# Final batch of the slot-dispatch stage: low-part subtractions handed from GpSimd to VectorE, with their semaphore and the last-window orders of TensorE, VectorE and GpSimd

A Trainium2 kernel in raw Bass, reviewed for correctness before it was run.

## The reference

~~~python
import numpy as np
import jax
import jax.numpy as jnp
def _softmax(x, axis=-1):
    return jax.nn.softmax(x, axis=axis)
def _gelu(x):
    return jax.nn.gelu(x, approximate=True)
def _silu(x):
    return jax.nn.silu(x)
def _sigmoid(x):
    return jax.nn.sigmoid(x)
def _layernorm(x, axis=-1, eps=1e-05):
    m = jnp.mean(x, axis=axis, keepdims=True)
    v = jnp.var(x, axis=axis, keepdims=True)
    return (x - m) / jnp.sqrt(v + eps)
def _scatter_add(tgt, idx, src, axis=0):
    return tgt.at[idx].add(src)
def _segment_sum(src, seg, n):
    return jax.ops.segment_sum(src, seg, n)
kernel_name = 'mk_seq_postln_d1_jaxref_r4_3487b8'
def setup_inputs(seed: int=0):
    np.random.seed(seed)
    _w = jnp.asarray
    def _L0_attn_setup():
        import jax, jax.numpy as jnp
        import numpy as np
        N_HEAD = 16
        LATENT = 32
        def _rotate_half(x):
            xe = x[..., ::2]
            xo = x[..., 1::2]
            return jnp.stack((-xo, xe), axis=-1).reshape(x.shape)
        def _rope_tables(T, latent_dim, dtype):
            inv_freq = 1.0 / 10000.0 ** (jnp.arange(0, latent_dim, 2, dtype=jnp.float32) / latent_dim)
            t = jnp.arange(T, dtype=jnp.float32)
            freqs = jnp.outer(t, inv_freq)
            cos = jnp.repeat(jnp.cos(freqs), 2, axis=-1)[:, :latent_dim]
            sin = jnp.repeat(jnp.sin(freqs), 2, axis=-1)[:, :latent_dim]
            return (cos.astype(dtype), sin.astype(dtype))
        key = jax.random.key(seed)
        ks = jax.random.split(key, 14)
        C = 256
        hd = C // N_HEAD
        L = LATENT
        s = 0.02
        return {'x': jax.random.normal(ks[0], (4, 512, C), jnp.float32), 'c_attn_w': jax.random.normal(ks[1], (3 * C, C), jnp.float32) * s, 'c_attn_b': jnp.zeros((3 * C,), jnp.float32), 'q2l_w': jax.random.normal(ks[2], (L, hd), jnp.float32) * s, 'q2l_b': jnp.zeros((L,), jnp.float32), 'kv2l_w': jax.random.normal(ks[3], (L, hd), jnp.float32) * s, 'kv2l_b': jnp.zeros((L,), jnp.float32), 'l2o_w': jax.random.normal(ks[4], (hd, L), jnp.float32) * s, 'l2o_b': jnp.zeros((hd,), jnp.float32), 'wqk_w': jax.random.normal(ks[5], (L, L), jnp.float32) * s, 'wqk_b': jnp.zeros((L,), jnp.float32), 'cproj_w': jax.random.normal(ks[6], (C, C), jnp.float32) * s, 'cproj_b': jnp.zeros((C,), jnp.float32)}
    _L0_attn_in = _L0_attn_setup()
    def _L0_ffn_setup():
        import jax, jax.numpy as jnp
        import numpy as np
        B, N, D = (4, 1024, 256)
        E, S, F = (16, 64, 512)
        DO = 256
        EPS = 1e-05
        def _layernorm(x, g, b):
            mu = jnp.mean(x, axis=-1, keepdims=True)
            var = jnp.mean(jnp.square(x - mu), axis=-1, keepdims=True)
            return (x - mu) * jax.lax.rsqrt(var + EPS) * g + b
        key = jax.random.key(seed)
        ks = jax.random.split(key, 8)
        d = {'x': jax.random.normal(ks[0], (B, N, D), dtype=jnp.float32), 'norm_g': jnp.ones((D,), jnp.float32), 'norm_b': jnp.zeros((D,), jnp.float32), 'slot_g': jnp.ones((D,), jnp.float32), 'slot_b': jnp.zeros((D,), jnp.float32), 'scale': jnp.ones((1,), jnp.float32), 'slot_embeds': jax.random.normal(ks[1], (E, S, D), jnp.float32) / np.sqrt(D), 'Wg': jax.random.normal(ks[2], (E, D, F), jnp.float32) * np.sqrt(2.0 / (D + F)), 'bg': jnp.zeros((E, F), jnp.float32), 'Wu': jax.random.normal(ks[3], (E, D, F), jnp.float32) * np.sqrt(2.0 / (D + F)), 'bu': jnp.zeros((E, F), jnp.float32), 'Wd': jax.random.normal(ks[4], (E, F, DO), jnp.float32) * np.sqrt(2.0 / (F + DO)), 'bd': jnp.zeros((E, DO), jnp.float32)}
        return d
    _L0_ffn_in = _L0_ffn_setup()
    _d = {'L0_attn_x': _L0_attn_in['x'], 'L0_attn_c_attn_w': _L0_attn_in['c_attn_w'], 'L0_attn_c_attn_b': _L0_attn_in['c_attn_b'], 'L0_attn_q2l_w': _L0_attn_in['q2l_w'], 'L0_attn_q2l_b': _L0_attn_in['q2l_b'], 'L0_attn_kv2l_w': _L0_attn_in['kv2l_w'], 'L0_attn_kv2l_b': _L0_attn_in['kv2l_b'], 'L0_attn_l2o_w': _L0_attn_in['l2o_w'], 'L0_attn_l2o_b': _L0_attn_in['l2o_b'], 'L0_attn_wqk_w': _L0_attn_in['wqk_w'], 'L0_attn_wqk_b': _L0_attn_in['wqk_b'], 'L0_attn_cproj_w': _L0_attn_in['cproj_w'], 'L0_attn_cproj_b': _L0_attn_in['cproj_b'], 'L0_ffn_norm_g': _L0_ffn_in['norm_g'], 'L0_ffn_norm_b': _L0_ffn_in['norm_b'], 'L0_ffn_slot_g': _L0_ffn_in['slot_g'], 'L0_ffn_slot_b': _L0_ffn_in['slot_b'], 'L0_ffn_scale': _L0_ffn_in['scale'], 'L0_ffn_slot_embeds': _L0_ffn_in['slot_embeds'], 'L0_ffn_Wg': _L0_ffn_in['Wg'], 'L0_ffn_bg': _L0_ffn_in['bg'], 'L0_ffn_Wu': _L0_ffn_in['Wu'], 'L0_ffn_bu': _L0_ffn_in['bu'], 'L0_ffn_Wd': _L0_ffn_in['Wd'], 'L0_ffn_bd': _L0_ffn_in['bd']}
    _x0 = _d['L0_attn_x']
    _d['L0_attn_x'] = jax.random.normal(jax.random.fold_in(jax.random.key(seed), 1), (8, 512, 256), dtype=_x0.dtype)
    del _x0
    return _d
def reference(L0_attn_x, L0_attn_c_attn_w, L0_attn_c_attn_b, L0_attn_q2l_w, L0_attn_q2l_b, L0_attn_kv2l_w, L0_attn_kv2l_b, L0_attn_l2o_w, L0_attn_l2o_b, L0_attn_wqk_w, L0_attn_wqk_b, L0_attn_cproj_w, L0_attn_cproj_b, L0_ffn_norm_g, L0_ffn_norm_b, L0_ffn_slot_g, L0_ffn_slot_b, L0_ffn_scale, L0_ffn_slot_embeds, L0_ffn_Wg, L0_ffn_bg, L0_ffn_Wu, L0_ffn_bu, L0_ffn_Wd, L0_ffn_bd):
    def _L0_attn_ref(x, c_attn_w, c_attn_b, q2l_w, q2l_b, kv2l_w, kv2l_b, l2o_w, l2o_b, wqk_w, wqk_b, cproj_w, cproj_b):
        import jax, jax.numpy as jnp
        import numpy as np
        N_HEAD = 16
        LATENT = 32
        def _rotate_half(x):
            xe = x[..., ::2]
            xo = x[..., 1::2]
            return jnp.stack((-xo, xe), axis=-1).reshape(x.shape)
        def _rope_tables(T, latent_dim, dtype):
            inv_freq = 1.0 / 10000.0 ** (jnp.arange(0, latent_dim, 2, dtype=jnp.float32) / latent_dim)
            t = jnp.arange(T, dtype=jnp.float32)
            freqs = jnp.outer(t, inv_freq)
            cos = jnp.repeat(jnp.cos(freqs), 2, axis=-1)[:, :latent_dim]
            sin = jnp.repeat(jnp.sin(freqs), 2, axis=-1)[:, :latent_dim]
            return (cos.astype(dtype), sin.astype(dtype))
        B, T, C = x.shape
        H = N_HEAD
        hd = C // H
        L = q2l_w.shape[0]
        qkv = x @ c_attn_w.T + c_attn_b
        q, k, v = jnp.split(qkv, 3, axis=2)
        def heads(t):
            return t.reshape(B, T, H, hd).transpose(0, 2, 1, 3)
        q, k, v = (heads(q), heads(k), heads(v))
        q_lat = q @ q2l_w.T + q2l_b
        k_lat = k @ kv2l_w.T + kv2l_b
        v_lat = v @ kv2l_w.T + kv2l_b
        cos, sin = _rope_tables(T, L, x.dtype)
        cos = cos[None, None]
        sin = sin[None, None]
        q_lat = q_lat * cos + _rotate_half(q_lat) * sin
        k_lat = k_lat * cos + _rotate_half(k_lat) * sin
        q_for_k = q_lat @ wqk_w.T + wqk_b
        att = jnp.einsum('bhql,bhkl->bhqk', q_for_k, k_lat) * L ** (-0.5)
        causal = jnp.tril(jnp.ones((T, T), dtype=bool))
        att = jnp.where(causal[None, None], att, -jnp.inf)
        att = jax.nn.softmax(att, axis=-1)
        y_lat = jnp.einsum('bhqk,bhkl->bhql', att, v_lat)
        y = y_lat @ l2o_w.T + l2o_b
        y = y.transpose(0, 2, 1, 3).reshape(B, T, C)
        return y @ cproj_w.T + cproj_b
    def _L0_ffn_ref(x, norm_g, norm_b, slot_g, slot_b, scale, slot_embeds, Wg, bg, Wu, bu, Wd, bd):
        import jax, jax.numpy as jnp
        import numpy as np
        B, N, D = (4, 1024, 256)
        E, S, F = (16, 64, 512)
        DO = 256
        EPS = 1e-05
        def _layernorm(x, g, b):
            mu = jnp.mean(x, axis=-1, keepdims=True)
            var = jnp.mean(jnp.square(x - mu), axis=-1, keepdims=True)
            return (x - mu) * jax.lax.rsqrt(var + EPS) * g + b
        x = _layernorm(x, norm_g, norm_b)
        se = _layernorm(slot_embeds, slot_g, slot_b) * scale
        logits = jnp.einsum('bnd,esd->bnes', x, se)
        dispatch = jax.nn.softmax(logits, axis=1)
        combine = jax.nn.softmax(logits.reshape(x.shape[0], x.shape[1], -1), axis=-1)
        slots = jnp.einsum('bnd,bnes->besd', x, dispatch)
        gate = jax.nn.gelu(jnp.einsum('besd,edf->besf', slots, Wg) + bg[None, :, None, :], approximate=False)
        up = jnp.einsum('besd,edf->besf', slots, Wu) + bu[None, :, None, :]
        eout = jnp.einsum('besf,efo->beso', gate * up, Wd) + bd[None, :, None, :]
        eout = eout.reshape(eout.shape[0], -1, eout.shape[-1])
        return jnp.einsum('bns,bso->bno', combine, eout)
    x = L0_attn_x
    x = _layernorm(x + _L0_attn_ref(x, L0_attn_c_attn_w, L0_attn_c_attn_b, L0_attn_q2l_w, L0_attn_q2l_b, L0_attn_kv2l_w, L0_attn_kv2l_b, L0_attn_l2o_w, L0_attn_l2o_b, L0_attn_wqk_w, L0_attn_wqk_b, L0_attn_cproj_w, L0_attn_cproj_b), axis=-1)
    x = _layernorm(x + _L0_ffn_ref(x, L0_ffn_norm_g, L0_ffn_norm_b, L0_ffn_slot_g, L0_ffn_slot_b, L0_ffn_scale, L0_ffn_slot_embeds, L0_ffn_Wg, L0_ffn_bg, L0_ffn_Wu, L0_ffn_bu, L0_ffn_Wd, L0_ffn_bd), axis=-1)
    return x
_drawn_inputs = setup_inputs
def setup_inputs(seed=0):
    import zlib
    import numpy as np
    out = dict(_drawn_inputs(seed))
    spreads = {'L0_attn_c_attn_b': (0.0, 0.8),
     'L0_attn_q2l_b': (0.0, 0.8),
     'L0_attn_kv2l_b': (0.0, 0.8),
     'L0_attn_l2o_b': (0.0, 0.1),
     'L0_attn_wqk_b': (0.0, 0.8),
     'L0_attn_cproj_b': (0.0, 0.1),
     'L0_ffn_norm_g': (1.0, 0.2),
     'L0_ffn_norm_b': (0.0, 0.1),
     'L0_ffn_slot_g': (1.0, 0.2),
     'L0_ffn_slot_b': (0.0, 0.1),
     'L0_ffn_bg': (0.0, 0.1),
     'L0_ffn_bu': (0.0, 0.1),
     'L0_ffn_bd': (0.0, 0.1)}
    factors = {'L0_attn_c_attn_w': 8.0,
     'L0_attn_q2l_w': 8.0,
     'L0_attn_kv2l_w': 8.0,
     'L0_attn_l2o_w': 8.0,
     'L0_attn_wqk_w': 8.0}
    for name, (base, spread) in spreads.items():
        noise = np.random.default_rng([zlib.crc32(name.encode()), seed]).standard_normal(out[name].shape)
        drawn = base * np.exp(spread * noise) if base else spread * noise
        out[name] = jnp.asarray(drawn.astype(out[name].dtype))
    for name, factor in factors.items():
        out[name] = (out[name] * factor).astype(out[name].dtype)
    return out
~~~

## The kernel before

This version passed the check below.

Parts that the change does not touch are left out, as marked.

~~~python
import concourse.bass as bass
from concourse import mybir
B, T, C = 8, 512, 256
H, HD, L = 16, 16, 32
E, S, F, DO = 16, 64, 512, 256
P = 128
GH = P // L
G = H // GH
NT = T // P
NC = C // P
NS = E * S // P
NF = F // P
NP = E // 2
TERMS = 3
KS_ROWS = TERMS * L
EPS = 1e-5
SCALE = float(L) ** -0.5
MASKED = -1e30
RSQRT_MAGIC = 1597463007.0
NEWTON = 3
RING = 3
QUAD = 4
GROUP_SLOTS = 8
SPAN = G * GROUP_SLOTS
MAX_UNITS = ((0, 0, 4), (1, 0, 4), (2, 0, 2), (2, 2, 2), (3, 0, 2), (3, 2, 2))
EXP_UNITS = ((0, 0, 2), (0, 2, 2), (1, 0, 2), (1, 2, 2), (2, 0, 4), (3, 0, 4))
EXP_LAST = (1, 3, 4, 5)
STACK = tuple((n, h) for n in range(TERMS) for h in range(GH))
STACK_SHARES = (STACK[0::2], STACK[1::2])
SHARED_STACKS = 1
ROPE_TURNED = (("sin", 0, 0),)
EARLY_FILLERS = 8
FILLERS = {("lat", 0, 0): 4}
PV_WITH = (1, 1, 3, 3)
UNIT_SLOTS = GROUP_SLOTS / len(MAX_UNITS)
PE_AT = {"lat": -20.25, "wqk": -9.25, "max": 0.0, "neg": 11.0, "exp": 13.25, "v": 14.55, "pv": 15.75, "yT": 28.75, "yTT": 53.5, "cproj": 58.5, "wv": -10.384, "seT": 5.624}
ACT_AT = {"stack": -9.0, "xth": -30.5, "lat": -22.0, "khi": -12.85, "qhi": -9.58, "neg": 9.57, "exp": 11.74, "y": 22.25, "yTT": 52.85, "apply": 76.25, "wlat": -30.402, "senorm": -2.024, "seT": 7, "seh": 9.429}
DVE_AT = {"xtl": -32.0, "blat": -28.9, "kvrows": -28.8, "slotg": -28.781, "shuffle": -21.3, "cos": -17.25, "qlo": -10.0, "max": -3.11, "negmax": 6.05, "v": 11.5, "yT": 26.15, "cproj": 55.1, "ln": 56.75, "wlat": -30.314, "wv": -17.071, "sestat": -23.24, "sescale": -7.5, "sel": 9.985}
POOL_AT = {"sin": -26.06, "add": -23.69, "klo": -21.92, "mask": 2.69, "bias": 42.5}
SP_AT = {"xt": -52.5, "x": 28.5, "stack": -22.15, "store": 83.25}
PE_EARLY = {("lat", 0, 1): -11.099, ("lat", 0, 2): -6.473, ("lat", 0, 3): 2.93, ("wqk", 0, 0): -9.817, ("wqk", 0, 1): -5.784, ("wqk", 0, 2): 5.42, ("v", 0): 14.309}
ACT_EARLY = {("lat", 0, 1): -17.39, ("lat", 0, 2): -6.025, ("lat", 0, 3): 2.059, ("khi", 0, 0): -14.377, ("khi", 0, 1): -5.841, ("khi", 0, 2): 5.453, ("qhi", 0, 0): -13.3, ("qhi", 0, 1): -4.402, ("qhi", 0, 2): 4.692, ("xth", 1): 1.5, ("stack", 0, 0): -6.105}
DVE_EARLY = {("shuffle", 0, 0): -18.709, ("shuffle", 0, 1): -12.839, ("shuffle", 0, 2): -6.098, ("cos", 0, 0): -18.483, ("cos", 0, 1): -8.794, ("cos", 0, 2): 0.11, ("qlo", 0, 0): -11.852, ("qlo", 0, 1): -3.193, ("qlo", 0, 2): 3.507, ("xtl", 1): 0.126, ("v", 0): 11.369}
POOL_EARLY = {("sin", 0, 0): -27.356, ("sin", 0, 1): -14.142, ("sin", 0, 2): -12.276, ("add", 0, 0): -20.727, ("add", 0, 1): -14.137, ("add", 0, 2): -5.746, ("klo", 0, 0): -20.699, ("klo", 0, 1): -12.957, ("klo", 0, 2): -2.743}
SP_EARLY = {("stack", 0, 0): -23.836, ("stack", 0, 1): -10.032, ("stack", 0, 2): -1.655}
def order(at, front=(), last=(), join=(), early={}):
    todo = []
    def add(slot, step):
# ... lines 49 to 73 left out
    for w in range(-2, B):
        for name, ahead, *more in (last if w == B - 1 else front):
            b = ahead if name == "weight" else w + ahead
            if 0 <= b < B:
                left = join[n] if n < len(join) else 0
                while len(attention) > left:
                    steps.append(attention.pop(0))
# ... lines 81 to 97 left out
PE_FRONT = (
    ("sumT", -1, 1), ("topT", 0), ("c2", 0, 0), ("zT", 1), ("c2", 0, 1), ("topB", 0), ("sumB", -1, 1), ("slots", -1, 1), ("s1", 1, 0),
    ("c2", 0, 2), ("c2", 0, 3), ("s1", 1, 1), ("sumT", 0, 0), ("s1", 1, 2), ("s1", 1, 3), ("sumB", 0, 0), ("slots", 0, 0),
)
ACT_FRONT = (
    ("c2", 0, 0), ("c2", 0, 1), ("xn", 1), ("e", 0, 0), ("e", 0, 1), ("sumB", -1, 1), ("zh", 1), ("e", 0, 2), ("c2", 0, 2), ("s1", 1, 0),
    ("c2", 0, 3), ("e", 0, 3), ("s1", 1, 1), ("s1", 1, 2), ("s1", 1, 3), ("sumB", 0, 0),
)
DVE_FRONT = (
    ("sumT", -1, 1), ("topT", 0), ("zT", 1), ("sub", 0, 0), ("sub", 0, 1), ("xn", 1), ("sub", 0, 2), ("sub", 0, 3), ("slots", -1, 1),
    ("s1", 1, 0), ("s1", 1, 1), ("sumT", 0, 0), ("s1", 1, 2), ("s1", 1, 3), ("rows", 1), ("slots", 0, 0),
)
POOL_FRONT = (
    ("lo", 0, 0), ("lo", 0, 1), ("sum", 0, 0), ("lo", 0, 2), ("zl", 1), ("lo", 0, 3), ("sum", 0, 1),
)
SP_FRONT = (("c2", 0, 0), ("c2", 0, 1), ("slots", -1, 1), ("z", 2), ("slots", 0, 0), ("c2", 0, 2), ("c2", 0, 3))
PE_LAST = (
    ("topT", 0), ("c2", 0, 0), ("sumT", -1, 1), ("topB", 0), ("sumB", -1, 1), ("slots", -1, 1), ("c2", 0, 1), ("slots", 0, 0),
    ("sumT", 0, 0), ("slots", 0, 1), ("sumB", 0, 0), ("c2", 0, 2), ("sumT", 0, 1), ("c2", 0, 3), ("sumB", 0, 1),
)
ACT_LAST = (
    ("c2", 0, 0), ("e", 0, 0), ("e", 0, 1), ("sumB", -1, 1), ("e", 0, 2), ("c2", 0, 1), ("e", 0, 3), ("weight", 0, 1),
    ("weight", 0, 2), ("weight", 0, 3), ("early", 0), ("sumB", 0, 0), ("c2", 0, 2), ("late", 0), ("c2", 0, 3), ("sumB", 0, 1),
)
DVE_LAST = (
    ("topT", 0), ("sumT", -1, 1), ("sub", 0, 0), ("sub", 0, 1), ("sub", 0, 2), ("sub", 0, 3), ("slots", -1, 1), ("weight", 0, 1),
    ("sumT", 0, 0), ("weight", 0, 2), ("early", 0), ("slots", 0, 0), ("late", 0), ("sumT", 0, 1), ("slots", 0, 1),
)
POOL_LAST = (
    ("lo", 0, 0), ("lo", 0, 1), ("sum", 0, 0), ("lo", 0, 2), ("lo", 0, 3), ("sum", 0, 1),
)
SP_LAST = (("weight", 0, 1), ("weight", 0, 2), ("weight", 0, 3), ("early", 0, 0), ("slots", -1, 1), ("early", 0, 1), ("late", 0), ("slots", 0, 0),
           ("c2", 0, 0), ("c2", 0, 1), ("c2", 0, 2), ("c2", 0, 3), ("slots", 0, 1))
PE_JOIN = (20, 8, 4, 3, 1)
ACT_JOIN = (11, 7, 4, 2, 1, 1, 1, 1, 1, 1, 1, 1, 1, 1, 1, 1, 1, 1, 1, 1, 1, 1, 1, 1, 1, 1, 1, 1, 1, 1, 1, 1, 1, 1, 1, 1, 1)
DVE_JOIN = (5, 4, 4, 3, 2, 2)
SP_JOIN = (5, 4, 2, 2, 2, 2, 2, 2, 2, 2, 2, 1, 1, 1)
POOL_JOIN = ()
LAST_SLOTS = {("slots", B - 1, 0): 0, ("sumT", B - 1, 0): 1, ("slots", B - 1, 1): 2, ("sumB", B - 1, 0): 1, ("c2", B - 1, 2): 3, ("sumT", B - 1, 1): 1,
              ("c2", B - 1, 3): 3, ("sumB", B - 1, 1): 1}
PAIR_STEPS = ("lat", "max", "exp", "v", "yTT", "cproj", "wv", "seT", "zT", "s1", "topT", "topB", "sumT", "sumB", "c2", "slots")
MISC_STEPS = ("wqk", "neg", "yT")
def block_kernel(nc, a, out):
    f32, f32r, bf16, i32 = mybir.dt.float32, mybir.dt.float32r, mybir.dt.bfloat16, mybir.dt.int32
    ALU, ACT, AX = mybir.AluOpType, mybir.ActivationFunctionType, mybir.AxisListType
# ... lines 143 to 145 left out
    x1_dram = nc.dram_tensor("x1_dram", (B, P, NT * C), f32).ap()
    z_dram = nc.dram_tensor("z_dram", (B, P, NT * C), f32).ap()
    c2_dram = nc.dram_tensor("c2_dram", (B, P, NS * T), f32).ap()
    sl_dram = nc.dram_tensor("sl_dram", (E, P, NC, B, S), f32).ap()
    KB = 1024
    at = [(nc.sbuf_base + 63) // 64 * 64]
    def place(name, shape, dt, offset=None):
        size = 2 if dt == bf16 else 4
        for n in shape[1:]:
            size *= n
        size = (size + 31) // 32 * 32
        base = at[0] if offset is None else offset
        if offset is None:
            at[0] += size
# ... lines 160 to 307 left out
    ring = [nc.alloc_psum_tensor(f"ring{r}", [P, 2, 512], f32) for r in range(RING)]
    tail = nc.alloc_psum_tensor("tail", [P, 2, 512], f32)
# ... lines 310 to 327 left out
    max_placed = [sem(f"max_placed{g}") for g in range(G)]
    neg_ready = sem("neg_ready")
    masked = sem("masked")
    ln_ready, applied = sem("ln_ready"), sem("applied")
    x1_stored, z_stored = sem("x1_stored"), sem("z_stored")
    dve_chain = sem("dve_chain")
    z_loaded = [sem(f"z_loaded{i}") for i in range(2)]
    z_high, z_low, xn_high, xn_low = sem("z_high"), sem("z_low"), sem("xn_high"), sem("xn_low")
    s1_max, rows_ready = sem("s1_max"), sem("rows_ready")
    topped, shifted, e_made, d_low, summed = (sem(n) for n in ("topped", "shifted", "e_made", "d_low", "summed"))
    c2_stored, sl_stored = [sem(f"c2_stored{k}") for k in range(4)], [sem(f"sl_stored{h}") for h in range(2)]
    waited = sem("waited")
    w_loaded = [[sem(f"w_loaded{i}_{k}") for k in range(4)] for i in range(2)]
    bias_loaded = [sem(f"bias_loaded{i}") for i in range(2)]
    w_high, w_low, w_low_pool = sem("w_high"), sem("w_low"), sem("w_low_pool")
    early_high, early_loaded, wd_low = sem("early_high"), sem("early_loaded"), sem("wd_low")
    gated, hid_high, hid_low = sem("gated"), sem("hid_high"), sem("hid_low")
    down_filled, down_drained = sem("down_filled"), sem("down_drained")
    eo_placed = [sem(f"eo_placed{i}") for i in range(2)]
    c2_loaded = [[sem(f"c2_loaded{i}_{k}") for k in range(NS // 2)] for i in range(2)]
    x1_loaded = [sem(f"x1_loaded{i}") for i in range(2)]
    c2_used = sem("c2_used")
    acc_filled, acc_drained = [sem(f"acc_filled{i}") for i in range(2)], [sem(f"acc_drained{i}") for i in range(2)]
    scale_ready, out_ready = sem("scale_ready"), sem("out_ready")
    out_stored = [sem(f"out_stored{i}") for i in range(2)]
    def slot(step):
        return slot_of[step]
    def fill_count(step, done=1):
        return turn_of[step] + done
    def misc_count(step, done=1):
        return misc_no[step] + done
# ... lines 359 to 361 left out
    def stack_rows(engine, g, n, h):
        rows = slice(h * L, (h + 1) * L)
        parts = (slice(1, 3), slice(0, 4, 2), slice(1, 4, 2))[n]
        engine.dma_start(fp(qks[n * L:(n + 1) * L, g, :, h, :]), fp(stg[g % 2][rows, parts, :])).then_inc(stacked[g], 16)
    def group(b, g, done=1):
        return b * G + g + done
# ... lines 368 to 373 left out
    FIRST_SPLITS = (1, 2, 3, 0)
    READY = (B - 1) * S
    GBD_DVE, LOW_DVE, BLAT_DVE, ROWS_DVE, STAT_DVE, WV_DVE = 1, 5, 9, 11, 15, 16
    SE_DVE = WV_DVE + 2 + 3 * NEWTON + 1
    MASK_READY, POOL_SETUP = 8, 10
    IN_LAT, IN_SMALL, IN_ROPE, IN_SG, IN_SE, IN_TAIL = 5, 7, 2, 3, 1, 4
    ATTN_CHAIN, COMBINE_CHAIN = G + G + 3 + 1 + 3 * NEWTON, 13
    CHAIN = B * ATTN_CHAIN + B * 2
    cos2, sin2 = (bcast(t[:, :].unsqueeze(1), [P, 2, T]) for t in (cos, sin))
    GU_FIRST = (slot(("slots", B - 1, 1)) + 1) % RING
    GU_FILLS = [len(range((r - GU_FIRST) % RING, 2 * NF, RING)) for r in range(RING)]
# ... lines 385 to 393 left out
    EARLY = 3
    HALVES = (range(0, NT // 2), range(NT // 2, NT))
    def mm3(dst, lh, ll, rh, rl, first, last):
        nc.tensor.matmul(dst, lh, rh, start=first, stop=False)
        nc.tensor.matmul(dst, ll, rh, start=False, stop=False)
        return nc.tensor.matmul(dst, lh, rl, start=False, stop=last)
    def fp(ap):
        return ap.bitcast(f32)
    def first(p):
# ... lines 403 to 409 left out
    with nc.Block() as block:
        @block.sync
        def _(sp):
# ... lines 413 to 423 left out
            sp.dma_start(l2b[:, :], a["l2o_bias"]).then_inc(in_small, 16)
            sp.dma_start(se[:, :, :], a["slots"].rearrange("(n p) d -> p n d", p=P)).then_inc(in_se, 16)
            x_t(1)
            sp.dma_start(cw[:, :, :], a["cproj_t"].rearrange("(c p) n -> p c n", p=P)).then_inc(in_tail, 16)
# ... lines 428 to 446 left out
            for st in order(SP_AT, SP_FRONT, SP_LAST, SP_JOIN, SP_EARLY):
# ... lines 448 to 457 left out
                elif name == "stack":
# ... lines 459 to 461 left out
                    if b:
                        done = ("exp", b - 1, g, len(EXP_UNITS) - 1)
                        sp.wait_ge(pair_filled[slot(done)], fill_count(done))
                    for n, h in STACK_SHARES[0] if group(b, g, 0) < SHARED_STACKS else STACK:
                        stack_rows(sp, g, n, h)
                elif name == "store":
# ... lines 468 to 470 left out
                elif name == "z":
                    if b < 2:
                        for read in (("lat", B - 1, G - 1), ("v", B - 1)):
                            sp.wait_ge(pair_filled[slot(read)], fill_count(read))
                        load_z(b)
                    else:
                        sp.wait_ge(pair_filled[slot(("zT", b - 2))], fill_count(("zT", b - 2)))
                        sp.wait_ge(z_low, b - 1)
                        load_z(b)
                    if b == B - 1:
                        sp.wait_ge(x1_stored, B * 16)
                        for k in range(1, 4):
                            load_weight(0, 1, k)
                        for i in range(2):
                            load_bias(0, i)
                elif name == "c2":
                    n = st[2]
                    sp.wait_ge(pair_drained[slot(st)], fill_count(st))
                    sp.dma_start(c2_dram[b, :, 2 * n * T:2 * (n + 1) * T], c2s[n][:, :, :]).then_inc(c2_stored[n], 16)
                elif name == "early":
                    sp.wait_ge(sl_stored[0], (B - 1) * NC * 16)
                    e = st[2]
                    if e == 1:
                        sp.wait_ge(summed, 4 * b + 1)
                    sp.dma_start(sl[e][:, :, 0:READY], sl_dram[e, :, :, 0:B - 1, :].rearrange("p c b s -> p c (b s)")).then_inc((w_loaded[0][0], early_loaded)[e], 16)
                elif name == "late":
                    done = ("slots", B - 1, 0)
                    sp.wait_ge(pair_drained[slot(done)], fill_count(done))
                    sp.dma_start(sl[1][:, :, READY:], sls[0][:, :, S:2 * S]).then_inc(w_loaded[1][0], 16)
                elif name == "weight":
                    if st == ("weight", 0, 1):
                        read = ("s1", B - 1, NT - 1)
                        sp.wait_ge(pair_filled[slot(read)], fill_count(read))
                    load_weight(0, b, st[2])
                elif name == "slots":
                    h = st[2]
                    sp.wait_ge(pair_drained[slot(st)], fill_count(st))
                    for d in range(NC):
                        dst = sl_dram[h * (E // 2):(h + 1) * (E // 2), :, d, b, :].rearrange("e p s -> p e s")
                        sp.dma_start(dst, sls[h][:, d, :].rearrange("p (e s) -> p e s", s=S)).then_inc(sl_stored[h], 16)
            def reload(p, i):
                n = 2 * p + i
                for count, k in ((1, 0), (2, 1)):
                    sp.wait_ge(w_low, 3 if first(p) and i == 0 else 3 * n + count)
                    apart(sp)
                    load_weight(p + 1, i, k)
# ... lines 517 to 542 left out
            def load_c2(q, i, k):
                b = 2 * q + i
                sp.dma_start(c2[i][:, 2 * k:2 * k + 2, :], c2_dram[b, :, 2 * k * T:2 * (k + 1) * T].rearrange("p (n t) -> p n t", n=2)).then_inc(c2_loaded[i][k], 16)
            def load_x1(q, i):
                sp.dma_start(x1b[i][:, :, :], x1_dram[2 * q + i, :, :]).then_inc(x1_loaded[i], 16)
# ... lines 548 to 586 left out
        def _(pool):
# ... lines 588 to 591 left out
            nc.gpsimd.memset(zeros[:, :, :], 0.0).then_inc(pool_ready, 1)
            pool.wait_ge(pool_ready, 5)
            for m in (ident, identb):
                nc.gpsimd.affine_select(out=m[:, :], in_=m[:, :], compare_op=ALU.not_equal, fill=1.0, base=0,
                                        pattern=[[-1, P]], channel_multiplier=1).then_inc(pool_ready, 1)
            nc.gpsimd.affine_select(out=maskb[:, :, :], in_=maskb[:, :, :], compare_op=ALU.is_ge, fill=MASKED, base=0,
                                    pattern=[[0, GH], [-1, P]], channel_multiplier=1).then_inc(pool_ready, 1)
            pool.wait_ge(pool_ready, MASK_READY)
            nc.gpsimd.memset(va[:, :, :, HD:L], 1.0).then_inc(pool_ready, 1)
            pool.wait_ge(pool_ready, 9)
            nc.gpsimd.memset(fp(qks[KS_ROWS:KS_ROWS + 2, :, 1, :, :]), 1.0).then_inc(pool_ready, 1)
            pool.wait_ge(pool_ready, POOL_SETUP)
            pool.wait_ge(setup_dve, GBD_DVE)
            g3 = gbd[:, :].rearrange("p (h o) -> p h o", o=HD)
            nc.gpsimd.affine_select(out=g3, in_=g3, compare_op=ALU.is_ge, fill=0.0, base=0,
                                    pattern=[[-HD, P // HD], [0, HD]], channel_multiplier=1).then_inc(gbd_masked, 1)
            pool.wait_ge(gbd_masked, 1)
            nc.gpsimd.affine_select(out=g3, in_=g3, compare_op=ALU.is_ge, fill=0.0, base=HD - 1,
                                    pattern=[[HD, P // HD], [0, HD]], channel_multiplier=-1).then_inc(gbd_masked, 1)
            pool.wait_ge(in_rope, IN_ROPE * 16)
            for st in order(POOL_AT, POOL_FRONT, POOL_LAST, POOL_JOIN, POOL_EARLY):
                name, b = st[:2]
                if name == "sin":
                    g = st[2]
                    if st in ROPE_TURNED:
                        src = ("lat", b, g)
                        pool.wait_ge(pair_drained[slot(src)], fill_count(src))
                        nc.gpsimd.tensor_tensor(out=rope[:, :, :], in0=lat[:, :, :], in1=cos2, op=ALU.mult).then_inc(cosed, 1)
                    else:
                        pool.wait_ge(shuffled, group(b, g))
                        nc.gpsimd.tensor_tensor(out=rot[:, :, :], in0=rot[:, :, :], in1=sin2, op=ALU.mult).then_inc(sined, 1)
                elif name == "add":
                    g = st[2]
                    if ("sin", b, g) not in ROPE_TURNED:
                        pool.wait_ge(sined, group(b, g))
                        pool.wait_ge(cosed, group(b, g))
                        nc.gpsimd.tensor_tensor(out=rope[:, :, :], in0=rope[:, :, :], in1=rot[:, :, :], op=ALU.add).then_inc(roped, 1)
                elif name == "klo":
                    g = st[2]
                    pool.wait_ge(k_high, group(b, g))
                    nc.gpsimd.tensor_tensor(out=stg[g % 2][:, 3, :], in0=rope[:, 1, :], in1=fp(stg[g % 2][:, 2, :]),
                                            op=ALU.subtract).then_inc(k_low, 1)
                elif name == "mask":
                    g, j = st[2:]
                    for u, unit in enumerate(EXP_UNITS):
                        if unit[0] == j:
                            done = ("exp", b, g, u)
                            pool.wait_ge(pair_drained[slot(done)], fill_count(done))
                    m = pt[j][:, :, 0:P]
                    nc.gpsimd.affine_select(out=m, in_=m, compare_op=ALU.is_ge, fill=0.0, base=0,
                                            pattern=[[0, GH], [1, P]], channel_multiplier=-1).then_inc(masked, 1)
                elif name == "bias":
                    if b == 0:
                        pool.wait_ge(in_tail, IN_TAIL * 16)
                    pool.wait_ge(x_loaded[b % 2], (b // 2 + 1) * 16)
                    nc.gpsimd.tensor_tensor(out=x[b % 2][:, :, :], in0=x[b % 2][:, :, :],
                                            in1=bcast(cpb[:, :].unsqueeze(1), [P, NT, C]), op=ALU.add).then_inc(x_biased, 1)
                elif name == "lo":
                    u = st[2]
                    h, rows = u // 2, slice(u % 2 * 2, u % 2 * 2 + 2)
                    pool.wait_ge(e_made, 4 * b + u + 1)
                    if b == 0 and u == 0:
                        last_read(pool, 2)
                    elif b == 0 and u == 2:
                        pool.wait_ge(y_filled, B * G)
                    nc.gpsimd.tensor_tensor(out=dl[h][:, rows, :], in0=e2[u][:, :, :], in1=fp(dh[h][:, rows, :]), op=ALU.subtract).then_inc(d_low, 1)
                elif name == "sum":
                    h = st[2]
                    n = 4 * b + 2 * h + 2
                    pool.wait_ge(e_made, n)
                    nc.gpsimd.tensor_tensor(out=e2[2 * h][:, :, :], in0=e2[2 * h][:, :, :], in1=e2[2 * h + 1][:, :, :], op=ALU.add).then_inc(summed, 1)
                    pool.wait_ge(summed, n - 1)
                    nc.gpsimd.tensor_tensor(out=e2[2 * h][:, 0, :], in0=e2[2 * h][:, 0, :], in1=e2[2 * h][:, 1, :], op=ALU.add).then_inc(summed, 1)
                elif name == "zl":
                    pool.wait_ge(z_high, b + 1)
                    nc.gpsimd.tensor_tensor(out=zl[b % 2][:, :, :], in0=z[b % 2][:, :, :], in1=fp(zh[b % 2][:, :, :]),
                                            op=ALU.subtract).then_inc(z_low, 1)
            def split_low(p, i):
                n = 2 * p + i
                pool.wait_ge(w_high, n * 4 + 3)
                nc.gpsimd.tensor_tensor(out=wul[i][:, :, :], in0=wu[i][:, :, :], in1=fp(wuh[i][:, :, :]), op=ALU.subtract).then_inc(w_low_pool, 1)
            def expert(p, i, more):
                if more:
                    split_low(p + i, 1 - i)
                for f in range(NF):
                    n = (2 * p + i) * NF + f
                    pool.wait_ge(hid_high, n + 1)
                    nc.gpsimd.tensor_tensor(out=hl[:, f, :], in0=hid[f % 2][:, :], in1=fp(hh[:, f, :]), op=ALU.subtract).then_inc(hid_low, 1)
            pool.wait_ge(w_high, FIRST_SPLITS.index(3) + 1)
            nc.gpsimd.tensor_tensor(out=wdl[0][:, :, :], in0=wd[0][:, :, :], in1=fp(wdh[0][:, :, :]), op=ALU.subtract).then_inc(wd_low, 1)
            def pair(p):
                for i in range(2):
                    expert(p, i, True)
            repeat(pool, pair, NP - 1)
            expert(NP - 1, 0, True)
            expert(NP - 1, 1, False)
        @block.scalar
        def _(act):
# ... lines 690 to 708 left out
            for st in order(ACT_AT, ACT_FRONT, ACT_LAST, ACT_JOIN, ACT_EARLY):
# ... lines 710 to 766 left out
                elif name == "neg":
# ... lines 768 to 774 left out
                    act.wait_ge(misc_drained, misc_count(st))
                    act.dma_start(fp(qks[KS_ROWS:KS_ROWS + 2, g, 0, :, :]), fp(mts[g % 2][:, :])).then_inc(max_placed[g], 16)
                elif name == "exp":
                    j, h, heads = EXP_UNITS[st[3]]
# ... lines 779 to 836 left out
                elif name == "e":
# ... lines 838 to 850 left out
                    nc.scalar.activation(dh[h][:, rows, :], e2[u][:, :, :], ACT.Exp)
                    nc.scalar.activation(e2[u][:, :, :], e2[u][:, :, :], ACT.Exp).then_inc(e_made, 1)
                elif name == "sumB":
                    h = st[2]
# ... lines 855 to 935 left out
        def _(dve):
# ... lines 937 to 961 left out
            def split_low(p, i, k):
                dve.wait_ge(w_high, (2 * p + i) * 4 + (FIRST_SPLITS.index(k) if first(p) and i == 0 else k) + 1)
                if k == 0:
                    for c in range(NC):
# ... lines 966 to 970 left out
            for st in order(DVE_AT, DVE_FRONT, DVE_LAST, DVE_JOIN, DVE_EARLY):
# ... lines 972 to 975 left out
                if name == "xtl":
                    dve.wait_ge(x_high, b + 1)
                    nc.vector.tensor_tensor(out=xtl[b % 2][:, :, :], in0=xt[b % 2][:, :, :], in1=fp(xth[b % 2][:, :, :]), op=ALU.subtract).then_inc(x_low, 1)
                elif name == "v":
                    dve.wait_ge(full, fill_count(st))
# ... lines 981 to 1012 left out
                elif name == "wv":
# ... lines 1014 to 1016 left out
                    nc.vector.tensor_copy(bv[:, :], tile[:, 0, C:2 * C])
                    nc.vector.tensor_tensor(out=wvl[:, :, :], in0=tile[:, :, 0:C], in1=fp(wvh[:, :, :]), op=ALU.subtract).then_inc(empty, 1)
                elif name == "sestat":
                    dve.wait_ge(in_se, IN_SE * 16)
# ... lines 1021 to 1031 left out
                elif name == "sel":
                    c = st[2]
                    dve.wait_ge(se_high, c + 1)
                    nc.vector.tensor_tensor(out=sel_[:, c, :], in0=seT[:, c, :], in1=fp(seh[:, c, :]), op=ALU.subtract).then_inc(se_ready, 1)
                elif name == "shuffle":
                    g = st[2]
# ... lines 1038 to 1057 left out
                elif name == "qlo":
                    g = st[2]
                    dve.wait_ge(q_high, group(b, g))
                    nc.vector.scalar_tensor_tensor(out=stg[g % 2][:, 0, :], in0=misc[:, :], scalar=bwq[:, 0:1],
                                                   in1=fp(stg[g % 2][:, 1, :]), op0=ALU.add, op1=ALU.subtract).then_inc(misc_drained, 1)
                elif name == "max":
                    g = st[2]
# ... lines 1065 to 1068 left out
                elif name == "negmax":
# ... lines 1070 to 1076 left out
                    nc.vector.scalar_tensor_tensor(out=negmax[:, g, 1, :, :].bitcast(f32r), in0=mx[:, g, :, :], scalar=-1.0,
                                                   in1=negmax[:, g, 0, :, :], op0=ALU.mult, op1=ALU.subtract).then_inc(neg_ready, 1)
                elif name == "yT":
                    g = st[2]
# ... lines 1081 to 1118 left out
                elif name == "xn":
                    dve.wait_ge(xn_high, b + 1)
                    nc.vector.tensor_tensor(out=xnl[:, :, :], in0=xn[:, :, :], in1=fp(xnh[:, :, :]), op=ALU.subtract).then_inc(xn_low, 1)
                elif name == "s1":
                    n = st[2]
# ... lines 1124 to 1136 left out
                elif name == "rows":
# ... lines 1138 to 1140 left out
                    nc.vector.reciprocal(rowsum_r[:, b, :], cs[:, b % 2, :]).then_inc(rows_ready, 1)
                elif name == "topT":
                    dve.wait_ge(full, fill_count(st))
                    nc.vector.tensor_reduce(out=m2[:, :], in_=tile[:, :, :].rearrange("p k (j q) -> p (k j) q", q=P), axis=AX.X, op=ALU.max,
                                            negate=True).then_inc(empty, 1)
                elif name == "sub":
                    u = st[2]
                    h, rows = u // 2, slice(u % 2 * 2, u % 2 * 2 + 2)
                    src = ("topB", b)
                    if u == 0:
# ... lines 1151 to 1153 left out
                    elif u % 2 == 0:
                        read = ("sumT", b - 1, h)
                        dve.wait_ge(pair_filled[slot(read)], fill_count(read))
                    nc.vector.tensor_tensor(out=e2[u][:, :, :], in0=s1s[b % 2][:, rows, h * 512:(h + 1) * 512],
                                            in1=bcast(pairs[slot(src)][:, h, :].unsqueeze(1), [P, 2, 512]),
                                            op=ALU.add).then_inc(shifted if u < 3 else pair_drained[slot(src)], 1)
                elif name == "sumT":
                    n = slice(st[2] * 4, st[2] * 4 + 4)
                    dve.wait_ge(full, fill_count(st))
                    blink(nc.vector.tensor_reduce(out=es[:, n], in_=tile[:, 0, :].rearrange("p (j q) -> p j q", q=P), axis=AX.X, op=ALU.add))
                    nc.vector.reciprocal(res[:, n], es[:, n]).then_inc(empty, 1)
                elif name == "slots":
                    h = st[2]
                    dve.wait_ge(full, fill_count(st))
                    dve.wait_ge(sl_stored[h], b * NC * 16)
                    if b == 0:
                        read = ("cproj", B - 1)
                        dve.wait_ge(pair_filled[slot(read)], fill_count(read))
                    dve.wait_ge(pair_drained[slot(("sumB", b, h))], fill_count(("sumB", b, h)))
                    for d in range(NC):
                        last = nc.vector.scalar_tensor_tensor(out=sls[h][:, d, :], in0=tile[:, d, :], scalar=ng[:, d:d + 1], in1=sls[h][:, 1, :],
                                                              op0=ALU.mult, op1=ALU.mult)
                    last.then_inc(empty, 1)
                elif name == "early":
                    dve.wait_ge(early_high, 1)
                    for c in range(NC):
                        nc.vector.scalar_tensor_tensor(out=sll[0][:, c, 0:READY], in0=sl[0][:, c, 0:READY], scalar=nb_[:, c:c + 1],
                                                       in1=fp(slh[0][:, c, 0:READY]), op0=ALU.add, op1=ALU.subtract)
                elif name == "late":
                    dve.wait_ge(w_high, len(FIRST_SPLITS))
                    for c in range(NC):
                        last = nc.vector.scalar_tensor_tensor(out=sll[0][:, c, READY:], in0=sls[0][:, c, 0:S], scalar=nb_[:, c:c + 1],
                                                              in1=fp(slh[0][:, c, READY:]), op0=ALU.add, op1=ALU.subtract)
                    last.then_inc(w_low, 1)
                elif name == "weight":
                    split_low(0, b, st[2])
            assert chain[0] == CHAIN, chain[0]
            def hidden(p, i, f):
                n = (2 * p + i) * NF
# ... lines 1193 to 1262 left out
        def _(pe):
# ... lines 1264 to 1283 left out
            for st in pe_steps:
# ... lines 1285 to 1426 left out
                elif name == "topB":
                    src = ("topT", b)
                    pe.wait_ge(pair_drained[slot(src)], fill_count(src))
                    for n in range(NS):
                        last = nc.tensor.transpose(tile[:, n // 4, n % 4 * P:(n % 4 + 1) * P], bcast(m2[:, n:n + 1], [P, P]), ident[:, :])
                    last.then_inc(full, 1)
                elif name == "sumT":
                    h = st[2]
                    pe.wait_ge(summed, 4 * b + 2 * h + 2)
                    for j in range(4):
                        last = nc.tensor.transpose(tile[:, 0, j * P:(j + 1) * P], e2[2 * h][:, 0, j * P:(j + 1) * P], ident[:, :])
                    last.then_inc(full, 1)
                elif name == "sumB":
                    h = st[2]
                    src = ("sumT", b, h)
                    pe.wait_ge(pair_drained[slot(src)], fill_count(src))
                    for j in range(4):
                        last = nc.tensor.transpose(tile[:, 0, j * P:(j + 1) * P], bcast(res[:, 4 * h + j:4 * h + j + 1], [P, P]), ident[:, :])
                    last.then_inc(full, 1)
                elif name == "c2":
                    n = st[2]
                    if n == 0:
                        for t in range(NT):
                            src = ("s1", b, t)
                            pe.wait_ge(pair_drained[slot(src)], fill_count(src))
                    for k in range(2):
                        for t in range(NT):
                            last = nc.tensor.transpose(tile[:, k, t * P:(t + 1) * P], c1[b % 2][:, t, (2 * n + k) * P:(2 * n + k + 1) * P], ident[:, :])
                    last.then_inc(full, 1)
                elif name == "slots":
                    h = st[2]
                    if h == 0:
                        pe.wait_ge(z_low, b + 1)
                    for d in range(NC):
                        for t in range(NT):
                            if d == 0 and t % 2 == 0:
                                pe.wait_ge(d_low, 4 * b + 2 * h + t // 2 + 1)
                            last = mm3(tile[:, d, :], zh[b % 2][:, t, d * P:(d + 1) * P], zl[b % 2][:, t, d * P:(d + 1) * P], dh[h][:, t, :], dl[h][:, t, :],
                                       t == 0, t == NT - 1)
                    last.then_inc(full, 1)
            def gate_up(p, i, f):
                r = gu_slot(i, f)
                pe.wait_ge(gu_drained[r], gu_count(p, i, f, 0))
                if first(p) and i * NF + f < RING:
                    pe.wait_ge(pair_drained[r], FILLS[r])
                if f == 0:
                    pe.wait_ge(w_low, 3 if first(p) and i == 0 else (2 * p + i) * 3 + 2)
                    if not (first(p) and i == 0):
                        pe.wait_ge(w_low_pool, 2 * p + i)
                cols = slice(f * P, (f + 1) * P)
                for k, (wh, wlo) in enumerate(((wgh[i], wgl[i]), (wuh[i], wul[i]))):
                    for c in range(NC):
                        last = mm3(ring[r][:, k, :], wh[:, c, cols], wlo[:, c, cols], slh[i][:, c, :], sll[i][:, c, :], c == 0, c == NC - 1)
                last.then_inc(gu_filled[r], 1)
            def down_step(p, i, tile=tail):
# ... lines 1482 to 1488 left out
                for m in range(B // 2):
                    rows = slice(m * P, (m + 1) * P)
                    for f in range(NF):
                        last = mm3(tile[:, m // 2, m % 2 * DO:(m % 2 + 1) * DO], hh[:, f, rows], hl[:, f, rows], wdh[i][:, f, :], wdl[i][:, f, :],
                                   f == 0, f == NF - 1)
                last.then_inc(down_filled, 1)
# ... lines 1495 to 1544 left out
def kernel(**inputs):
# ... lines 1546 to 1560 left out
    arrays = {
        "x": n["x"], "x_t": n["x"].transpose(0, 2, 1), "c_attn_w": n["c_attn_w"],
        "b_qk": blocks(n["c_attn_b"][0:2 * C]), "b_v": blocks(n["c_attn_b"][2 * C:3 * C]),
        "cos_t": np.tile(np.cos(angle), (GH, 1)), "sin_t": np.tile(np.sin(angle) * sign, (GH, 1)),
        "wl": wl, "wq": wq, "b_lat": np.stack([np.tile(n["q2l_b"], GH), np.tile(n["kv2l_b"], GH)], axis=1), "b_wq": np.tile(n["wqk_b"], GH)[:, None],
        "kv_rows": np.tile(n["kv2l_w"], (1, P // HD)), "kv2l_b": n["kv2l_b"],
        "l2o_rows": np.tile(n["l2o_w"].T, (1, P // HD)), "l2o_bias": np.tile(n["l2o_b"], P // HD)[None, :],
# ... lines 1568 to 1574 left out
    aps = {k: nc.dram_tensor(f"in_{k}", v.shape, mybir.dt.from_np(v.dtype), kind="ExternalInput").ap() for k, v in arrays.items()}
    out = nc.dram_tensor("out", (B, T, C), mybir.dt.float32, kind="ExternalOutput").ap()
# ... lines 1577 to 1580 left out
~~~

## The change

In the last batch, GpSimd computes four residuals `dl = e2 - dh` before its column sums, which delays the final slot matmuls and sums. The change gives those four subtractions to VectorE for `b == B - 1` only, under a new semaphore `d_low_last`, so GpSimd is left with just the sums. TensorE transposes the second half's sums before the third `c2` block, and VectorE takes the second `sumT` before `slots`. Three consumers of the old GpSimd order, namely the in-place sum, the early load of `sl[1]` and the slot matmuls, now wait on the new semaphore.

~~~diff
--- before.py
+++ after.py
@@ -112,20 +112,21 @@
 )
 SP_FRONT = (("c2", 0, 0), ("c2", 0, 1), ("slots", -1, 1), ("z", 2), ("slots", 0, 0), ("c2", 0, 2), ("c2", 0, 3))
 PE_LAST = (
     ("topT", 0), ("c2", 0, 0), ("sumT", -1, 1), ("topB", 0), ("sumB", -1, 1), ("slots", -1, 1), ("c2", 0, 1), ("slots", 0, 0),
-    ("sumT", 0, 0), ("slots", 0, 1), ("sumB", 0, 0), ("c2", 0, 2), ("sumT", 0, 1), ("c2", 0, 3), ("sumB", 0, 1),
+    ("sumT", 0, 0), ("slots", 0, 1), ("sumB", 0, 0), ("sumT", 0, 1), ("c2", 0, 2), ("c2", 0, 3), ("sumB", 0, 1),
 )
 ACT_LAST = (
     ("c2", 0, 0), ("e", 0, 0), ("e", 0, 1), ("sumB", -1, 1), ("e", 0, 2), ("c2", 0, 1), ("e", 0, 3), ("weight", 0, 1),
     ("weight", 0, 2), ("weight", 0, 3), ("early", 0), ("sumB", 0, 0), ("c2", 0, 2), ("late", 0), ("c2", 0, 3), ("sumB", 0, 1),
 )
 DVE_LAST = (
-    ("topT", 0), ("sumT", -1, 1), ("sub", 0, 0), ("sub", 0, 1), ("sub", 0, 2), ("sub", 0, 3), ("slots", -1, 1), ("weight", 0, 1),
-    ("sumT", 0, 0), ("weight", 0, 2), ("early", 0), ("slots", 0, 0), ("late", 0), ("sumT", 0, 1), ("slots", 0, 1),
+    ("topT", 0), ("sumT", -1, 1), ("sub", 0, 0), ("sub", 0, 1), ("sub", 0, 2), ("sub", 0, 3), ("lo", 0, 0), ("slots", -1, 1), ("lo", 0, 1),
+    ("lo", 0, 2), ("lo", 0, 3), ("sumT", 0, 0), ("weight", 0, 1), ("weight", 0, 2), ("early", 0), ("sumT", 0, 1), ("slots", 0, 0), ("late", 0),
+    ("slots", 0, 1),
 )
 POOL_LAST = (
-    ("lo", 0, 0), ("lo", 0, 1), ("sum", 0, 0), ("lo", 0, 2), ("lo", 0, 3), ("sum", 0, 1),
+    ("sum", 0, 0), ("sum", 0, 1),
 )
 SP_LAST = (("weight", 0, 1), ("weight", 0, 2), ("weight", 0, 3), ("early", 0, 0), ("slots", -1, 1), ("early", 0, 1), ("late", 0), ("slots", 0, 0),
            ("c2", 0, 0), ("c2", 0, 1), ("c2", 0, 2), ("c2", 0, 3), ("slots", 0, 1))
 PE_JOIN = (20, 8, 4, 3, 1)
@@ -339,8 +340,9 @@
     waited = sem("waited")
     w_loaded = [[sem(f"w_loaded{i}_{k}") for k in range(4)] for i in range(2)]
     bias_loaded = [sem(f"bias_loaded{i}") for i in range(2)]
     w_high, w_low, w_low_pool = sem("w_high"), sem("w_low"), sem("w_low_pool")
+    d_low_last = sem("d_low_last")
     early_high, early_loaded, wd_low = sem("early_high"), sem("early_loaded"), sem("wd_low")
     gated, hid_high, hid_low = sem("gated"), sem("hid_high"), sem("hid_low")
     down_filled, down_drained = sem("down_filled"), sem("down_drained")
     eo_placed = [sem(f"eo_placed{i}") for i in range(2)]
@@ -490,8 +492,9 @@
                 elif name == "early":
                     sp.wait_ge(sl_stored[0], (B - 1) * NC * 16)
                     e = st[2]
                     if e == 1:
+                        sp.wait_ge(d_low_last, 2)
                         sp.wait_ge(summed, 4 * b + 1)
                     sp.dma_start(sl[e][:, :, 0:READY], sl_dram[e, :, :, 0:B - 1, :].rearrange("p c b s -> p c (b s)")).then_inc((w_loaded[0][0], early_loaded)[e], 16)
                 elif name == "late":
                     done = ("slots", B - 1, 0)
@@ -658,8 +661,10 @@
                 elif name == "sum":
                     h = st[2]
                     n = 4 * b + 2 * h + 2
                     pool.wait_ge(e_made, n)
+                    if b == B - 1:
+                        pool.wait_ge(d_low_last, 2 * h + 1)
                     nc.gpsimd.tensor_tensor(out=e2[2 * h][:, :, :], in0=e2[2 * h][:, :, :], in1=e2[2 * h + 1][:, :, :], op=ALU.add).then_inc(summed, 1)
                     pool.wait_ge(summed, n - 1)
                     nc.gpsimd.tensor_tensor(out=e2[2 * h][:, 0, :], in0=e2[2 * h][:, 0, :], in1=e2[2 * h][:, 1, :], op=ALU.add).then_inc(summed, 1)
                 elif name == "zl":
@@ -1173,8 +1178,13 @@
                     for d in range(NC):
                         last = nc.vector.scalar_tensor_tensor(out=sls[h][:, d, :], in0=tile[:, d, :], scalar=ng[:, d:d + 1], in1=sls[h][:, 1, :],
                                                               op0=ALU.mult, op1=ALU.mult)
                     last.then_inc(empty, 1)
+                elif name == "lo":
+                    u = st[2]
+                    h, rows = u // 2, slice(u % 2 * 2, u % 2 * 2 + 2)
+                    dve.wait_ge(e_made, 4 * b + u + 1)
+                    nc.vector.tensor_tensor(out=dl[h][:, rows, :], in0=e2[u][:, :, :], in1=fp(dh[h][:, rows, :]), op=ALU.subtract).then_inc(d_low_last, 1)
                 elif name == "early":
                     dve.wait_ge(early_high, 1)
                     for c in range(NC):
                         nc.vector.scalar_tensor_tensor(out=sll[0][:, c, 0:READY], in0=sl[0][:, c, 0:READY], scalar=nb_[:, c:c + 1],
@@ -1459,9 +1469,12 @@
                         pe.wait_ge(z_low, b + 1)
                     for d in range(NC):
                         for t in range(NT):
                             if d == 0 and t % 2 == 0:
-                                pe.wait_ge(d_low, 4 * b + 2 * h + t // 2 + 1)
+                                if b < B - 1:
+                                    pe.wait_ge(d_low, 4 * b + 2 * h + t // 2 + 1)
+                                else:
+                                    pe.wait_ge(d_low_last, 2 * h + t // 2 + 1)
                             last = mm3(tile[:, d, :], zh[b % 2][:, t, d * P:(d + 1) * P], zl[b % 2][:, t, d * P:(d + 1) * P], dh[h][:, t, :], dl[h][:, t, :],
                                        t == 0, t == NT - 1)
                     last.then_inc(full, 1)
             def gate_up(p, i, f):
~~~

## The check

The check is the build for the chip, then a run in the instruction-level simulator with its race detector on. The run must end, and the outputs must be finite and agree with the reference within bounds. The ways it can end:

A. it passes
B. a data race: two accesses to the same memory (SBUF, PSUM or DRAM) that nothing orders, a PSUM bank conflict among them
C. a semaphore race: a wait that different increments can meet, or an increment or clear that is not ordered with a wait and can change what the wait sees
D. deadlock or hang: instructions wait on each other for ever, whether the build finds the cycle, the simulator stops, or the run times out
E. NaN or inf turns up in an output or on the way
F. wrong values: finite, but they differ from the reference by more than the check allows
G. a read of memory that was never written or still holds another tile's data, or an access out of bounds
H. the build refuses the kernel: no space, an operand or instruction that the hardware rules do not allow, or a check of the builder such as low-precision accumulation
I. the chip stops the program with an error

## The review, before the run

**Counts of `d_low_last`.** Only VectorE increments it, four times, in the order u = 0, 1, 2, 3.
- TensorE waits `2 * h + t // 2 + 1`, which gives 1, 2 for h = 0 and 3, 4 for h = 1. These match rows 0:2 and 2:4 of `dl[h]`.
- GpSimd waits `2 * h + 1`, which gives 1 and 3. SP waits 2.
- `d_low` now ends at 28. The guarded TensorE wait for b = 6, h = 1 needs 27 and 28, so it is met. No other wait on `d_low` is visible.

**`e2`, read by VectorE and overwritten by GpSimd.** The sum writes `e2[2 * h]` in place. Values 1 and 3 mean that the residuals of `e2[0]` and `e2[2]` have been read. `e2[1]` and `e2[3]` are only read by the sum, so a concurrent VectorE read is harmless.

**`sl[1]` load.** The old wait `summed, 4 * b + 1` fits a buffer laid over `e2[1]`. It used to cover the GpSimd residual of u = 1 by program order. The new `sp.wait_ge(d_low_last, 2)` restores that. The "late" part comes after VectorE's `slots`, which is later still.

**`dl` and `dh` reuse from batch 6.** ACT rewrites `dh[h]` before raising `e_made`, so it must already be ordered after the batch-6 slot matmuls. VectorE takes the same `e_made` value, `4 * b + u + 1`, that GpSimd took. Later users of `dl` and `dh` follow the slot matmuls, which wait for the residuals.

**Later users of `e2[3]`.** This place deserves the least trust. GpSimd's second sum waits for 3, not 4, so its completion no longer implies that residual u = 3 has finished reading.
- Consumers reached through TensorE's `sumT` for h = 1 are safe, because `slots` for h = 1 precedes it and waits for 4.
- ACT from `sumB` (h = 0) onward and SP's "late" are safe by the same kind of chain.
- One candidate is left: GpSimd's own write of `wdl[0]` after the sums, held only by `w_high` reaching 3. It would race if `wdl[0]` lay over `e2[3]`. The placement lines are not shown. The wait added for `e2[1]` suggests the overlays were reviewed.

**PSUM slot 1.** Its fill order is still `sumT` 0, `sumB` 0, `sumT` 1, `sumB` 1, so the turns do not change. Both `c2` blocks keep slot 3 in the same order. VectorE's wait for `sumB` 0 in `slots` now follows its own drain of `sumT` 1, so it is already met. ACT's write of `sls[0][:, 1, :]` is ordered through TensorE.

**Deadlock walk.**
- VectorE's first residual needs ACT's first `e`, which precedes ACT's `sumB` for batch 6. VectorE's batch-6 `slots` can therefore follow.
- Residuals 2 and 3 need ACT's `e` 2 and `e` 3, with `c2` 1 between them. TensorE issues `c2` 1 before the last batch's `slots`.
- `sumT` 1 needs `sumB` 0 drained and `summed` at 32. ACT reaches `sumB` 0 after "early", whose data SP loads before it blocks on `d_low_last`.
- VectorE's `sumT` 1 needs ACT's "early" and `sumB` 0. ACT's `c2` 2 follows TensorE's `sumT` 1, and ACT's "late" needs VectorE's `slots` 0, which now follows `sumT` 1. `sumB` 1 needs `sumT` 1 drained.
- Every edge points forward, so there is no cycle.

**Other state.** `w_low` increments keep their order: weight 1, weight 2, late. The number of `blink` calls is unchanged, so the `CHAIN` assertion holds. `res[:, 4:8]` is rewritten only after `sumT` 1 is filled, which is behind TensorE's previous `sumB` reads.

**Operands and numerics.** The subtraction is the same one GpSimd ran, on full-partition SBUF tensors that all start at partition 0. VectorE already does the same kind of split for `xnl` and `sel_`. One more semaphore is small against the 256 that the Trainium skill's overview page gives per core, of which some are reserved.

A 0.83, B 0.09, C 0.01, D 0.03, E 0.005, F 0.015, G 0.01, H 0.005, I 0.005.

Forecast: A

## The result

The version passed the check.

## An earlier try

An earlier version of this change failed with a data race:

~~~text
RaceCondition: Single-core race (core 0)
WRITE(sl1_182) without proper synchronization with prior op READ(e21_145) which is DVE instruction #849, but this WRITE is only synchronized with DVE instructions through #848. The current op is SDMA packets on HWDGE queue of SP (qSPDynamicHW) engines 0,1,2,3,4,5,6,7,8,9,10,11,12,13,14,15 (#498 on engine 0).
Prior Instruction I-5837 : DVE TensorTensor wait:S[e_made]>=30 out=[dt.float32r@dl0_149_set+1024:[[2048, 128], [1, 1024]]] in=[dt.float32@e21_145_set:[[1024, 128], [1, 1024]], dt.float32@dh0_148_set+1024:[[2048, 128], [1, 1024]]] op=AluOpType.subtract  update:S[d_low_last]++1
Current Instruction I-909 :  SP DMACopy wait:S[summed]>=29 out=[dt.float32@sl1_182_set:[[1024, 128], [512, 2], [1, 448]]] in=[dt.float32@sl_dram_set+131072:[[512, 256], [1, 1], [1, 448]]] queue=qSPDynamicHW mode=Copy oob_is_err=True cce_op=AluOpType.bypass single_packet=False ant_dge_precooked=False  update:S[early_loaded]+=16
~~~

From that version to this one:

~~~diff
--- before.py
+++ after.py
@@ -487,18 +487,19 @@
                             load_bias(0, i)
                 elif name == "c2":
                     n = st[2]
                     sp.wait_ge(pair_drained[slot(st)], fill_count(st))
                     sp.dma_start(c2_dram[b, :, 2 * n * T:2 * (n + 1) * T], c2s[n][:, :, :]).then_inc(c2_stored[n], 16)
                 elif name == "early":
                     sp.wait_ge(sl_stored[0], (B - 1) * NC * 16)
                     e = st[2]
                     if e == 1:
+                        sp.wait_ge(d_low_last, 2)
                         sp.wait_ge(summed, 4 * b + 1)
                     sp.dma_start(sl[e][:, :, 0:READY], sl_dram[e, :, :, 0:B - 1, :].rearrange("p c b s -> p c (b s)")).then_inc((w_loaded[0][0], early_loaded)[e], 16)
                 elif name == "late":
                     done = ("slots", B - 1, 0)
                     sp.wait_ge(pair_drained[slot(done)], fill_count(done))
                     sp.dma_start(sl[1][:, :, READY:], sls[0][:, :, S:2 * S]).then_inc(w_loaded[1][0], 16)
                 elif name == "weight":
                     if st == ("weight", 0, 1):
                         read = ("s1", B - 1, NT - 1)
~~~

## Which parts matter

Each of these was run through the same check:

- the change without its part at lines 494 to 494 (from `sp.wait_ge(summed, 4 * b + 1)`) of the kernel before: failed with a data race ("RaceCondition: Single-core race (core 0) / WRITE(sl1_182) without proper synchronization with prior op READ(e21_145) which is DVE instruction #849, but this WRITE is only synchronized with DVE instructions through #848. The current op is SDMA packets on HWDGE queue of SP (qSPDynamicHW) engines 0,1,2,3,4,5,6,7,8,9,10,11,12,13,14,15 (#498 on engine 0). / Prior Instruction I-5837 : DVE TensorTensor wait:S[e_made]>=30 out=[dt.float32r@dl0_149_set+1024:[[2048, 128], [1, 1024]]] in=[dt.float32@e21_145_set:[[1024, 128], [1, 1024]], dt.float32@dh0_148_set+1024:[")
- the change without its part at lines 1177 to 1463 (from `elif name == "early":`) of the kernel before: deadlocked ("DeadlockException: Deadlock detected! / simulate(): machine quiescent with 50 timeline(s) still parked — deadlock: /   core 0 I-11819: parked on DeviceAcquire { device: Engine { engine: PE, component: WAIT_STAGE }, role: OTHER, parts: DeviceParts { mask: 65535, mode: 0 } }")

## Why

**The load of `sl[1]` over `e2[1]`: decided by runs.** The tool names write `sl1_182` against read `e21_145`, so these two buffers share bytes.

- SP's old guard is `sp.wait_ge(summed, 4 * b + 1)`. For b = 7 it asks for 29. GpSimd raises `summed` four times a batch, so 29 is the first add of the h = 0 sum in the last batch.
- Before the change GpSimd ran ("lo", 0, 0), ("lo", 0, 1) and ("sum", 0, 0) in that order, so 29 also covered the u = 1 residual's read of `e2[1]`.
- With the residual on VectorE, that sum's wait on `d_low_last` is for `2 * h + 1` = 1, which covers the u = 0 residual and not u = 1. The u = 1 residual waits `e_made` >= 4·7 + 1 + 1 = 30, as the reported TensorTensor does.
- SP's ("slots", -1, 1) step, just ahead of ("early", 0, 1), waits for VectorE's drain of that tile. VectorE's list puts ("lo", 0, 1) right after that drain. This fits the report's "only synchronized with DVE instructions through #848", with the read at #849.

`sp.wait_ge(d_low_last, 2)` closes the gap. The earlier try lacked it, and the run without it gave the same race.

**A producer for the new count: decided by a run.** The part that holds VectorE's "lo" branch and TensorE's new waits was left out, and the kernel deadlocked.

- In code order, GpSimd's ("sum", 0, 0) of the last window waits for `d_low_last` >= 1, and nothing raises it. SP's wait for 2 is stuck too.
- TensorE falls back to `d_low` >= 4·7 + 1 = 29. GpSimd stops at 7·4 = 28, because `POOL_LAST` has no "lo" steps.
- The printed message does not say what the parked instruction I-11819 is.

**Counts.** VectorE raises `d_low_last` four times, in the order u = 0 to 3. TensorE's `2 * h + t // 2 + 1` gives 1, 2, 3, 4, one value per pair of `dl[h]` rows. The new waits on SP, GpSimd and TensorE use this count alone.

**In-place sums.** GpSimd overwrites `e2[0]` and `e2[2]`, which VectorE reads for u = 0 and u = 2. `pool.wait_ge(d_low_last, 2 * h + 1)` gives 1 and 3, which cover those reads. Without that wait, `e_made` would order ACT's writes but not VectorE's reads, and a race would be expected. That was not run.

**Order of the lists.** On VectorE, ("lo", 0, 3) comes ahead of ("sumT", 0, 1). On TensorE, ("slots", 0, 1) comes ahead of ("sumT", 0, 1) and waits for count 4. If VectorE's ("lo", 0, 3) stood after its ("sumT", 0, 1), VectorE would wait for TensorE's `sumT`, which stands behind `slots`, which waits for that residual. This cycle was not run.

Slot 1 keeps the order `sumT` 0, `sumB` 0, `sumT` 1, `sumB` 1, and slot 3 keeps `c2` 2, `c2` 3. Moving `sumT` 1 ahead of `c2` 2 therefore leaves each slot's order alone.

**Numerics.** The subtraction, its operands and its output are the same on the new engine, and the run agreed with the reference.

**What stays unsettled.** The second sum waits for 3, so GpSimd's later write of `wdl[0]` is not tied through `summed` to the u = 3 read of `e2[3]`. The race detector reported nothing there. The placement lines are left out, so the pass does not tell separate memory from an order gained by another route. The list reorders and the GpSimd wait were not tested one at a time.

## On a chip

The pass does not show values or timing on a chip, and no chip run is shown. The Trainium skill's SBUF page says a VectorE instruction with two SBUF inputs contends with a GpSimd instruction that reads SBUF, so the moved subtractions may block the GpSimd sums, or be blocked by them, for the length of an instruction; by that page this costs time, and whether the move pays is not shown.

## The review in hindsight

The forecast was right. The deciding step was to ask what the old `summed` wait had covered: "It used to cover the GpSimd residual of u = 1 by program order. The new `sp.wait_ge(d_low_last, 2)` restores that." The earlier try and the run without that line show exactly this race. The remark that `e2[1]` is only read by the sum is the other half: the in-place guard of 1 did not need to cover u = 1, so SP needed a wait of its own.

The counts, with 28 as the final `d_low` value and 1 to 4 for the new semaphore, also hold.

One step is weak. The doubt about `e2[3]` and `wdl[0]` was softened with "The wait added for `e2[1]` suggests the overlays were reviewed." One repaired overlay is no evidence about another. With the placement not visible, that place was an open risk, as the review's "This place deserves the least trust" says.

## What to carry to other kernels

When a read moves from one engine to another, list every wait on the old engine's later steps that covered the read only through program order, and give each an explicit wait on the new engine, unless another wait already orders it after the read. Include buffers laid over the same bytes: here the broken pair was a DMA load into `sl1` and a read of `e21`. When a wait moves to a new semaphore for one trip only, recount both semaphores on that trip, because the old one stops short and the new one needs its producer.
